# A change to a kernel

A Trainium2 kernel in Tile for eight cores. Each change is traced through the code before it is run; then its result is given, and at the end why.

## The inputs

From the reference program:

~~~python
kernel_name = 'mk_seq_preln_d1_jaxref_r4_5f5f25'
~~~

The reference program's inputs, by name, type and shape, before any split over the cores:

~~~text
L0_attn_x: bfloat16 [4, 512, 512]
L0_attn_W_in: bfloat16 [2048, 512]
L0_attn_conv_w: bfloat16 [1024, 1, 4]
L0_attn_conv_b: bfloat16 [1024]
L0_attn_W_out: bfloat16 [512, 1024]
L0_attn_W_mlp1: bfloat16 [2048, 512]
L0_attn_W_mlp2: bfloat16 [512, 2048]
L0_ffn_gate_w: bfloat16 [16, 512]
L0_ffn_gate_b: bfloat16 [16]
L0_ffn_w1: bfloat16 [16, 352, 512]
L0_ffn_b1: bfloat16 [16, 352]
L0_ffn_w2: bfloat16 [16, 512, 352]
L0_ffn_b2: bfloat16 [16, 512]
L0_ffn_w3: bfloat16 [16, 352, 512]
L0_ffn_b3: bfloat16 [16, 352]
L0_ffn_ws1: bfloat16 [704, 512]
L0_ffn_bs1: bfloat16 [704]
L0_ffn_ws2: bfloat16 [512, 704]
L0_ffn_bs2: bfloat16 [512]
L0_ffn_ws3: bfloat16 [704, 512]
L0_ffn_bs3: bfloat16 [704]
~~~

## The kernel

This version passes the check below.

~~~python
from contextlib import ExitStack
import ml_dtypes
import numpy as np
import concourse.bass as bass
from concourse import mybir
from concourse.kernels.custom_comms.operand import DstId, remote_transfer
from concourse.libnrt import PhysicalAddress, get_dma_mask_from_physical, logical_to_physical_core_id
BF = mybir.dt.bfloat16
F32 = mybir.dt.float32
I32 = mybir.dt.int32
AF = mybir.ActivationFunctionType
ALU = mybir.AluOpType
ACT = mybir.EngineType.Activation
DVE = mybir.EngineType.DVE
PE = mybir.EngineType.PE
POOL = mybir.EngineType.Pool
SP = mybir.EngineType.SP
P = 128
D = 512
T = 256
E = 16
H = 352
HS = 704
EPS = 1e-5
SLOTS = 6 * T
TABW = P + T + 2 * E + 4 + P + 1
PAD = 32
FIX = 8
def input_shard_spec():
    return {}
def kernel(tc, ins, outs):
    nc = tc.nc
    x_in = ins["L0_attn_x"][:].rearrange("b t d -> (b t) d")
    w_in = ins["L0_attn_W_in"]
    conv_w = ins["L0_attn_conv_w"]
    conv_b = ins["L0_attn_conv_b"]
    w_out = ins["L0_attn_W_out"]
    w_m1 = ins["L0_attn_W_mlp1"]
    w_m2 = ins["L0_attn_W_mlp2"]
    w1f = ins["L0_ffn_w1"][:].rearrange("e h d -> (e h) d")
    w3f = ins["L0_ffn_w3"][:].rearrange("e h d -> (e h) d")
    w2f = ins["L0_ffn_w2"][:].rearrange("e d h -> (e d) h")
    out = outs[0]
    ident_d = nc.inline_tensor(np.eye(P).astype(ml_dtypes.bfloat16), name="ident_tab")
    tab = np.zeros((P, TABW), np.float32)
    tab[:, 0:P] = np.triu(np.ones((P, P)))
    tab[:, P : P + T] = np.arange(1, T + 1)[None, :]
    tab[0:E, P + T : P + T + E] = np.triu(np.ones((E, E)), 1)
    tab[0:E, P + T + E : P + T + 2 * E] = np.eye(E)
    c0 = P + T + 2 * E
    for e in range(FIX, E):
        tab[e, c0 + (e - FIX) // 2] = 1.0
        tab[e, c0 + 4 + P] = (e - FIX) // 2
        for p in range(96):
            if p % E >= FIX and (p % E) // 2 == e // 2:
                tab[e, c0 + 4 + p] = 1.0
    place = np.zeros((P, 6), np.float32)
    place[:, 1] = np.arange(P) + 1
    for p in range(96):
        if p % E >= FIX:
            place[p, 0:2] = 2, p - p % E + FIX + p % 2 + 1
            place[p, 2:] = (np.arange(4) - (p % E - FIX) // 2) / 8
    place_d = nc.inline_tensor(place, name="place_tab")
    tab_d = nc.inline_tensor(tab.astype(ml_dtypes.bfloat16), name="route_tab")
    mask_d = nc.inline_tensor(
        np.repeat((np.arange(8) % 2).astype(np.float32)[:, None], 4, axis=1), name="halo_tab"
    )
    pid = nc.scalar.partition_id()
    with ExitStack() as st:
        const = st.enter_context(tc.sbuf_pool(name="const", bufs=1))
        wa = st.enter_context(tc.sbuf_pool(name="wa", bufs=1))
        we = st.enter_context(tc.sbuf_pool(name="we", bufs=2))
        act = st.enter_context(tc.sbuf_pool(name="act", bufs=1))
        work = st.enter_context(tc.sbuf_pool(name="work", bufs=3))
        ps_acc = st.enter_context(tc.psum_pool(name="ps_acc", bufs=2))
        ps_mm = st.enter_context(tc.psum_pool(name="ps_mm", bufs=1))
        xt = act.tile([P, 2, D], BF, name="xt", tag="xt")
        xv = x_in[bass.ds(pid * T, T), :].rearrange("(n p) d -> p n d", p=P)
        nc.scalar.dma_start(out=xt[:, 0, :], in_=xv[:, 0, :])
        xh = act.tile([4, D], BF, name="xh", tag="xh")
        nc.scalar.dma_start(out=xh[:], in_=x_in[bass.ds((pid // 2) * 512 + 252, 4), :])
        nc.scalar.dma_start(out=xt[:, 1, :], in_=xv[:, 1, :])
        hm = const.tile([4, 1], F32, name="hm")
        nc.scalar.dma_start(out=hm[:], in_=mask_d[bass.ds(pid, 1), :].rearrange("o p -> p o"))
        ident = const.tile([P, P], BF, name="ident")
        nc.gpsimd.dma_start(out=ident[:], in_=ident_d[:, :])
        banks = [ps_mm.tile([P, 512], F32, name=f"bank{i}") for i in range(6)]
        eps = const.tile([P, 1], F32, name="eps")
        nc.vector.memset(eps[:], EPS)
        warm = const.tile([P, 1], F32, name="warm")
        nc.scalar.activation(warm[:], eps[:], AF.Sqrt)
        idle = act.tile([P, 512], BF, name="idle", tag="sq")
        nc.vector.memset(idle[:], 0.0)
        for b in banks:
            nc.vector.memset(b[:], 0.0)
        for _ in range(18):
            nc.tensor.matmul(banks[0][:], idle[:, 0:P], idle[:], start=True, stop=True)
        silu = [act.tile([P, T], BF, name=f"silu{i}") for i in range(3)]
        for b in silu:
            nc.gpsimd.memset(b[:], 0.0)
        turn = [0]
        def bank():
            turn[0] += 1
            return banks[turn[0] % 6]
        def wtile(name, cols, rows):
            return wa.tile([P, cols, rows], BF, name=name, tag=name)
        wi = wtile("wi", 16, 512)
        for hf in range(2):
            for z in range(2):
                r0 = z * 1024 + hf * 512
                b0 = hf * 8 + z * 4
                nc.sync.dma_start_transpose(out=wi[:, b0 : b0 + 4, :], in_=w_in[r0 : r0 + 512, :])
        woT = wtile("woT", 8, 512)
        nc.sync.dma_start_transpose(out=woT[:], in_=w_out[:, :])
        m1T = wtile("m1T", 4, 2048)
        nc.sync.dma_start_transpose(out=m1T[:], in_=w_m1[:, :])
        m2T = wtile("m2T", 16, 512)
        nc.sync.dma_start_transpose(out=m2T[:], in_=w_m2[:, :])
        s1T = wtile("s1T", 4, HS)
        nc.sync.dma_start_transpose(out=s1T[:], in_=ins["L0_ffn_ws1"][:, :])
        s3T = wtile("s3T", 4, HS)
        nc.sync.dma_start_transpose(out=s3T[:], in_=ins["L0_ffn_ws3"][:, :])
        s2T = wtile("s2T", 6, 512)
        nc.sync.dma_start_transpose(out=s2T[:, 0:5, :], in_=ins["L0_ffn_ws2"][:, 0:640])
        nc.sync.dma_start_transpose(out=s2T[:, 5:6, :], in_=ins["L0_ffn_ws2"][:, 576:704])
        w1h, w3h, w2h = (ins[f"L0_ffn_w{i}"][:].tensor for i in (1, 3, 2))
        def buffers(e0):
            pool, tags = (wa, ("wi", "m1T", "woT")) if e0 == 8 else (we, ("w1T", "w3T", "w2T"))
            w1t = pool.tile([P, 4, 4 * H + PAD], BF, name=f"w1T{e0}", tag=tags[0])
            w3t = pool.tile([P, 4, 4 * H + PAD], BF, name=f"w3T{e0}", tag=tags[1])
            w2t = pool.tile([P, 3, 4 * D], BF, name=f"w2T{e0}", tag=tags[2])
            return w1t, w3t, w2t
        def load_four(e0):
            w1t, w3t, w2t = buffers(e0)
            for t, wf in ((w1t, w1f), (w3t, w3f)):
                nc.sync.dma_start_transpose(out=t[:, :, 0 : 4 * H], in_=wf[e0 * H : (e0 + 4) * H, :])
                nc.gpsimd.memset(t[:, :, 4 * H :], 0.0)
            nc.sync.dma_start_transpose(
                out=w2t[:], in_=bass.AP(w2h, e0 * D * H, [[H, 4 * D], [1, 3 * P]])
            )
            return [(w1t, w3t, w2t, j) for j in range(4)]
        def load_pairs(e0, pairs):
            w1t, w3t, w2t = buffers(e0)
            for j, g in zip((0, 2), pairs):
                lead = PAD if j == 0 else 0
                c0 = PAD + j * H
                for t, wh in ((w1t, w1h), (w3t, w3h)):
                    rows = bass.AP(wh, (FIX * H - lead) * D, [[2 * H * D, 4], [D, 2 * H + lead], [1, D]])
                    nc.sync.dma_start_transpose(
                        out=t[:, :, c0 - lead : c0 + 2 * H],
                        in_=rows[bass.ds(g, 1)].rearrange("o r d -> (o r) d"),
                    )
                rows = bass.AP(w2h, FIX * D * H - PAD, [[2 * D * H, 4], [H, 2 * D], [1, 3 * P]])
                nc.sync.dma_start_transpose(
                    out=w2t[:, :, j * D : (j + 2) * D],
                    in_=rows[bass.ds(g, 1)].rearrange("o r h -> (o r) h"),
                )
            return [(w1t, w3t, w2t, j) for j in range(4)]
        mv = act.tile([P, 3, 2], F32, name="mv")
        st6 = act.tile([P, 3, 6], F32, name="st6")
        nc.vector.memset(mv[:], 1.0)
        rows = const.tile([P, P], BF, name="rows")
        nc.vector.memset(rows[:], 0.0)
        minus_half = const.tile([P, 1], F32, name="minus_half")
        nc.vector.memset(minus_half[:], -0.5)
        sa = act.tile([P, 3], F32, name="sa")
        sb = act.tile([P, 3], F32, name="sb")
        sc = act.tile([P, 3], F32, name="sc")
        r1 = act.tile([P, 3], F32, name="r1")
        def stats(c, src, parts):
            nc.vector.bn_stats(out=st6[0:parts, c, :], in_=src)
            nc.vector.bn_aggr(out=mv[0:parts, c, :], in_=st6[0:parts, c, :])
        def roots(cs):
            nc.scalar.activation(sb[:, cs], mv[:, cs, 1], AF.Sqrt)
            nc.scalar.activation(sa[:, cs], mv[:, cs, 1], AF.Sqrt, bias=eps[:])
        def scales(cs):
            nc.vector.scalar_tensor_tensor(
                out=sc[:, cs], in0=sa[:, cs], scalar=float(1e-12 / np.sqrt(D)), in1=sb[:, cs],
                op0=ALU.mult, op1=ALU.max,
            )
            nc.vector.reciprocal(sc[:, cs], sc[:, cs])
        def flip(dst, src, kparts=P):
            bv = bank()[:].bitcast(BF)
            tp = bv[:, 0:512].rearrange("p (k t) -> p k t", k=4)
            for k in range(4):
                nc.tensor.transpose(
                    tp[:, k, 0:kparts], src[0:kparts, k * P : (k + 1) * P], ident[0:kparts, 0:kparts]
                )
            nc.vector.tensor_copy(dst, tp[:, :, 0:kparts])
        hT = act.tile([P, 4, T + 4], BF, name="hT", tag="hT")
        def first_h(n):
            h = work.tile([P, D], BF, name="h", tag="a1")
            nc.vector.tensor_scalar(
                out=h[:], in0=xt[:, n, :], scalar1=mv[:, 2 * n, 0:1], scalar2=sc[:, 2 * n : 2 * n + 1],
                op0=ALU.subtract, op1=ALU.mult,
            )
            return h
        rows_c = const.tile([8, P], BF, name="rows_c")
        nc.scalar.dma_start(out=rows_c[:], in_=conv_b[:].rearrange("(i p) -> i p", p=P))
        cwb = const.tile([P, 8, 4], BF, name="cwb")
        nc.scalar.dma_start(out=cwb[:], in_=conv_w[:].rearrange("(i p) o k -> p i (o k)", p=P))
        cw = const.tile([P, 8, 4], F32, name="cw")
        biasC = const.tile([P, 8], F32, name="biasC")
        hh = act.tile([4, D], BF, name="hh", tag="hh")
        with tc.manual_schedule(engines={DVE, ACT, PE}):
            stats(0, xt[:, 0, :], P)
            stats(1, xh[:], 4)
            roots(slice(0, 2))
            stats(2, xt[:, 1, :], P)
            scales(slice(0, 2))
            nc.vector.tensor_tensor(out=sc[0:4, 1:2], in0=sc[0:4, 1:2], in1=hm[:], op=ALU.mult)
            h0 = first_h(0)
            nc.vector.tensor_scalar(
                out=hh[:], in0=xh[:], scalar1=mv[0:4, 1, 0:1], scalar2=sc[0:4, 1:2],
                op0=ALU.subtract, op1=ALU.mult,
            )
            flip(hT[:, :, 4 : 4 + P], h0)
            flip(hT[:, :, 0:4], hh, 4)
            roots(slice(2, 3))
            nc.scalar.activation(warm[:], sa[:, 2:3], AF.Silu)
            nc.vector.tensor_copy(cw[:], cwb[:])
            bv = bank()[:].bitcast(BF)
            nc.tensor.transpose(bv[:, 0:8], rows_c[:], ident[0:8, 0:8])
            nc.vector.tensor_copy(biasC[:], bv[:, 0:8])
        scales(slice(2, 3))
        flip(hT[:, :, 4 + P : 4 + T], first_h(1))
        for bi, b in enumerate((ins["L0_ffn_b1"], ins["L0_ffn_b3"])):
            for i in range(3):
                r0 = bi * 48 + i * E
                hi, lo = min((i + 1) * P, H), max(i * P - PAD, 0)
                nc.gpsimd.dma_start(out=rows[r0 : r0 + FIX, 0 : hi - i * P], in_=b[0:FIX, i * P : hi])
                nc.gpsimd.dma_start(
                    out=rows[r0 + FIX : r0 + E, lo - i * P + PAD :], in_=b[FIX:E, lo : (i + 1) * P - PAD]
                )
        for bi, b in enumerate((ins["L0_ffn_bs1"], ins["L0_ffn_bs3"])):
            r0 = 96 + bi * 6
            nc.gpsimd.dma_start(
                out=rows[r0 : r0 + 5, :], in_=b[0:640].rearrange("(i p) -> i p", p=P)
            )
            nc.gpsimd.dma_start(
                out=rows[r0 + 5 : r0 + 6, :], in_=b[576:704].rearrange("(i p) -> i p", p=P)
            )
        gw = const.tile([E, D], BF, name="gw")
        nc.gpsimd.dma_start(out=gw[:], in_=ins["L0_ffn_gate_w"][:, :])
        gbb = const.tile([P, E], BF, name="gbb")
        nc.gpsimd.dma_start(
            out=gbb[:], in_=ins["L0_ffn_gate_b"][:].rearrange("(o e) -> o e", o=1).broadcast_to([P, E])
        )
        b2e = const.tile([E + 1, D], BF, name="b2e")
        nc.gpsimd.dma_start(out=b2e[0:E, :], in_=ins["L0_ffn_b2"][:, :])
        nc.gpsimd.dma_start(
            out=b2e[E : E + 1, :], in_=ins["L0_ffn_bs2"][:].rearrange("(o d) -> o d", o=1)
        )
        rt = const.tile([P, TABW], BF, name="rt")
        nc.gpsimd.dma_start(out=rt[:], in_=tab_d[:, :])
        tri, iota1, tab16 = rt[:, 0:P], rt[:, P : P + T], rt[0:E, P + T : P + T + 2 * E]
        c0 = P + T + 2 * E
        in_pair, same_pair, pair_no = rt[0:E, c0 : c0 + 4], rt[0:E, c0 + 4 : c0 + 4 + P], rt[0:E, c0 + 4 + P :]
        place_t = const.tile([P, 6], F32, name="place_t")
        nc.gpsimd.dma_start(out=place_t[:], in_=place_d[:, :])
        keep = const.tile([P, 2], F32, name="keep")
        nc.vector.memset(keep[:], 1.0)
        nc.vector.memset(keep[96:P, 0:1], 0.0)
        nc.vector.memset(keep[0:32, 1:2], 0.0)
        ones = const.tile([P, P], BF, name="ones")
        nc.vector.memset(ones[:], 1.0)
        biasT = const.tile([P, P], F32, name="biasT")
        y0 = act.tile([P, 2, D], F32, name="y0", tag="ya")
        sx = act.tile([P, 8, T], BF, name="sx", tag="sxg")
        g = act.tile([P, 8, T], BF, name="g")
        diag = act.tile([P, 32, P], BF, name="diag", tag="diag")
        def taps(i):
            for j in range(4):
                nc.vector.tensor_scalar(
                    out=diag[:, i * 4 + j, :], in0=ident[:], scalar1=cw[:, i, j : j + 1], scalar2=None,
                    op0=ALU.mult,
                )
        def xpart(i, n):
            pm = bank()
            for ii in range(2):
                c0 = ((i + ii) % 4) * P
                b0 = (i // 4) * 8
                for k in range(4):
                    nc.tensor.matmul(
                        pm[:, ii * 256 : ii * 256 + P + 4], wi[:, b0 + k, c0 : c0 + P],
                        hT[:, k, n * P : n * P + P + 4], start=(k == 0), stop=(k == 3),
                    )
            xs = work.tile([P, 2, P + 4], BF, name="xs", tag="xs")
            src = pm[:].rearrange("p (a t) -> p a t", a=2)[:, :, 0 : P + 4]
            if n == 0:
                nc.scalar.activation(xs[:], src, AF.Copy)
            else:
                nc.vector.tensor_copy(xs[:], src)
            return xs
        def conv(hf, n, xss):
            pc = bank()
            for ii in range(4):
                i = hf * 4 + ii
                for j in range(4):
                    nc.tensor.matmul(
                        pc[:, ii * P : (ii + 1) * P], diag[:, i * 4 + j, :],
                        xss[ii // 2][:, ii % 2, 1 + j : 1 + j + P], start=(j == 0), stop=(j == 3),
                    )
                nc.scalar.activation(
                    sx[:, i, n * P : (n + 1) * P], pc[:, ii * P : (ii + 1) * P], AF.Silu,
                    bias=biasC[:, i : i + 1],
                )
        def zpart(hf, n):
            pm = bank()
            for ii in range(4):
                for k in range(4):
                    nc.tensor.matmul(
                        pm[:, ii * P : (ii + 1) * P], wi[:, hf * 8 + 4 + k, ii * P : (ii + 1) * P],
                        hT[:, k, 4 + n * P : 4 + (n + 1) * P], start=(k == 0), stop=(k == 3),
                    )
            sz = work.tile([P, 4, P], BF, name="sz", tag="a1")
            nc.scalar.activation(sz[:].rearrange("p a t -> p (a t)"), pm[:], AF.Silu)
            return sz
        def gate(hf, n, sz):
            tok = slice(n * P, (n + 1) * P)
            nc.vector.tensor_tensor(
                out=g[:, hf * 4 : hf * 4 + 4, tok], in0=sx[:, hf * 4 : hf * 4 + 4, tok], in1=sz[:], op=ALU.mult
            )
        def win(n):
            for hf in range(2):
                xss = []
                for i in range(0, 4, 2):
                    if n == 0:
                        taps(4 * hf + i)
                        taps(4 * hf + i + 1)
                    xss.append(xpart(4 * hf + i, n))
                sz = zpart(hf, n)
                conv(hf, n, xss)
                gate(hf, n, sz)
        nb = act.tile([P, 2], F32, name="nb")
        x2 = act.tile([P, 2, D], F32, name="x2")
        ss2 = act.tile([P, 2], F32, name="ss2")
        h2T = act.tile([P, 4, T], BF, name="h2T", tag="h2T")
        def wout(n):
            pa = ps_acc.tile([P, 512], F32, name="pa", tag="acc")
            for k in range(8):
                nc.tensor.matmul(
                    pa[:], g[:, k, n * P : (n + 1) * P], woT[:, k, :], start=(k == 0), stop=(k == 7)
                )
            nc.vector.tensor_tensor(out=x2[:, n, :], in0=pa[:], in1=y0[:, n, :], op=ALU.add)
            sq = act.tile([P, D], BF, name="sq", tag="sq")
            nc.scalar.activation(sq[:], x2[:, n, :], AF.Square, accum_out=ss2[:, n : n + 1])
            s1 = ss2[:, n : n + 1]
            nc.vector.tensor_scalar_max(s1, s1, 1e-24)
            nc.gpsimd.tensor_tensor(out=s1, in0=s1, in1=minus_half[:], op=ALU.pow)
            h = work.tile([P, D], BF, name="h", tag="a1")
            nc.vector.tensor_scalar(
                out=h[:], in0=x2[:, n, :], scalar1=s1, scalar2=float(np.sqrt(D)),
                op0=ALU.mult, op1=ALU.mult,
            )
            nc.vector.tensor_tensor(out=x2[:, n, :], in0=x2[:, n, :], in1=xt[:, n, :], op=ALU.add)
            return h
        r = act.tile([P, 16, T], BF, name="r", tag="diag")
        def mlp1(n):
            for i in range(0, 16, 4):
                pm = bank()
                for ii in range(4):
                    c0 = (i + ii) * P
                    for k in range(4):
                        nc.tensor.matmul(
                            pm[:, ii * P : (ii + 1) * P], m1T[:, k, c0 : c0 + P],
                            h2T[:, k, n * P : (n + 1) * P], start=(k == 0), stop=(k == 3),
                        )
                rv = r[:, i : i + 4, n * P : (n + 1) * P]
                pv = pm[:].rearrange("p (a t) -> p a t", a=4)
                if (i // 4) % 2 == 0 or n == 0:
                    nc.scalar.activation(rv, pv, AF.Relu)
                else:
                    nc.vector.tensor_scalar_max(rv, pv, 0.0)
        xo = act.tile([P, 2, D], F32, name="xo", tag="ya")
        xn = act.tile([P, 2, D], BF, name="xn", tag="hT")
        st2 = act.tile([P, 2, 6], F32, name="st2")
        mv2 = act.tile([P, 2, 2], F32, name="mv2")
        r2 = act.tile([P, 2], F32, name="r2")
        def mlp2(n, mid=None):
            pa = ps_acc.tile([P, 512], F32, name="pa", tag="acc")
            for k in range(16):
                if k == 13 and mid:
                    mid()
                nc.tensor.matmul(
                    pa[:], r[:, k, n * P : (n + 1) * P], m2T[:, k, :],
                    start=(k == 0), stop=(k == 15),
                )
            nc.vector.tensor_tensor(out=xo[:, n, :], in0=pa[:], in1=x2[:, n, :], op=ALU.add)
            nc.vector.bn_stats(out=st2[:, n, :], in_=xo[:, n, :])
            nc.vector.bn_aggr(out=mv2[:, n, :], in_=st2[:, n, :])
            s1 = r2[:, n : n + 1]
            nc.vector.tensor_scalar_add(s1, mv2[:, n, 1:2], EPS)
            nc.gpsimd.tensor_tensor(out=s1, in0=s1, in1=minus_half[:], op=ALU.pow)
            nc.vector.tensor_scalar(
                out=xn[:, n, :], in0=xo[:, n, :], scalar1=mv2[:, n, 0:1], scalar2=s1,
                op0=ALU.subtract, op1=ALU.mult,
            )
        win(0)
        nc.vector.reciprocal(r1[:], sa[:])
        nc.vector.scalar_tensor_tensor(
            out=nb[:], in0=mv[:, 0:3:2, 0], scalar=-1.0, in1=r1[:, 0:3:2], op0=ALU.mult, op1=ALU.mult
        )
        for n in range(2):
            nc.scalar.activation(
                y0[:, n, :], xt[:, n, :], AF.Identity, bias=nb[:, n : n + 1], scale=r1[:, 2 * n : 2 * n + 1]
            )
        h0 = wout(0)
        win(1)
        flip(h2T[:, :, 0:P], h0)
        mlp1(0)
        h1 = wout(1)
        mlp2(0, lambda: flip(h2T[:, :, P:T], h1))
        gwT = const.tile([P, 4, E], BF, name="gwT")
        flip(gwT[:], gw, E)
        bv = bank()[:].bitcast(BF)
        nc.tensor.transpose(bv[:, 0:P], rows[:], ident[:])
        nc.vector.tensor_copy(biasT[:], bv[:, 0:P])
        gb = const.tile([P, E], F32, name="gb")
        nc.vector.tensor_copy(gb[:], gbb[:])
        mlp1(1)
        xnT = act.tile([P, 4, T], BF, name="xnT", tag="h2T")
        flip(xnT[:, :, 0:P], xn[:, 0, :])
        mlp2(1)
        cext = act.tile([P, 2, E + 1], F32, name="cext")
        nc.vector.memset(cext[:], 1.0)
        cbf = act.tile([P, 2, E + 1], BF, name="cbf")
        cT = act.tile([E + 1, T], BF, name="cT", tag="sq")
        msk = act.tile([P, 2, E], BF, name="msk")
        q = act.tile([P, 2, E], F32, name="q")
        cnt = act.tile([E, 1], BF, name="cnt")
        cntp = act.tile([E, 4], BF, name="cntp")
        ni = act.tile([1, 2 * E], I32, name="ni")
        ex = act.tile([P, 2, E], F32, name="ex")
        bi = act.tile([P, 2, E], F32, name="bi")
        m8 = act.tile([P, 2, 8], F32, name="m8")
        nm = act.tile([P, 2], F32, name="nm")
        sm = act.tile([P, 2], F32, name="sm")
        pg = bank()
        def logits(n):
            for k in range(4):
                nc.tensor.matmul(
                    pg[:, n * E : (n + 1) * E], xnT[:, k, n * P : (n + 1) * P], gwT[:, k, :],
                    start=(k == 0), stop=(k == 3),
                )
        def router():
            pv = pg[:, 0 : 2 * E].rearrange("p (n e) -> p n e", n=2)
            nc.vector.reduce_max(nm[:], pv, axis=mybir.AxisListType.X)
            nc.vector.tensor_scalar_mul(nm[:], nm[:], -1.0)
            yield
            for n in range(2):
                nc.scalar.activation(
                    ex[:, n, :], pv[:, n, :], AF.Exp, bias=nm[:, n : n + 1], accum_out=sm[:, n : n + 1]
                )
            yield
            nc.vector.reciprocal(sm[:], sm[:])
            for n in range(2):
                nc.vector.scalar_tensor_tensor(
                    out=bi[:, n, :], in0=ex[:, n, :], scalar=sm[:, n : n + 1], in1=gb[:],
                    op0=ALU.mult, op1=ALU.add,
                )
            for n in range(2):
                nc.vector.max(m8[:, n, :], bi[:, n, :])
            for n in range(2):
                nc.vector.tensor_scalar(
                    out=msk[:, n, :], in0=bi[:, n, :], scalar1=m8[:, n, 5:6], scalar2=None, op0=ALU.is_ge
                )
        def weights():
            for n in range(2):
                nc.vector.scalar_tensor_tensor(
                    out=cext[:, n, 0:E], in0=ex[:, n, :], scalar=sm[:, n : n + 1], in1=msk[:, n, :],
                    op0=ALU.mult, op1=ALU.mult,
                )
            nc.vector.tensor_copy(cbf[:], cext[:])
        def positions(mid):
            pq = bank()
            nc.tensor.matmul(pq[0:E, 64:65], msk[:, 0, :], ones[:, 0:1], start=True, stop=False)
            nc.tensor.matmul(pq[0:E, 64:65], msk[:, 1, :], ones[:, 0:1], start=False, stop=True)
            nc.vector.tensor_copy(cnt[:], pq[0:E, 64:65])
            mid()
            nc.vector.tensor_scalar(
                out=cntp[:], in0=in_pair, scalar1=pq[0:E, 64:65], scalar2=None, op0=ALU.mult
            )
            nc.tensor.matmul(pq[:, 0:E], tri, msk[:, 0, :], start=True, stop=True)
            nc.tensor.matmul(pq[:, E : 2 * E], tri, msk[:, 1, :], start=True, stop=False)
            nc.tensor.matmul(pq[:, E : 2 * E], ones[:], msk[:, 0, :], start=False, stop=True)
            nc.tensor.matmul(pq[0:1, 128 : 128 + 2 * E], cnt[:], tab16, start=True, stop=True)
            nc.tensor.matmul(pq[:, 192:196], ones[0:E, :], cntp[:], start=True, stop=True)
            nc.tensor.matmul(pq[:, 196:197], same_pair, cnt[:], start=True, stop=True)
            nc.vector.tensor_tensor(
                out=q[:], in0=pq[:, 0 : 2 * E].rearrange("p (n e) -> p n e", n=2), in1=msk[:], op=ALU.mult
            )
            nc.vector.tensor_scalar_max(ni[0:1, E : 2 * E], pq[0:1, 128 + E : 128 + 2 * E], 1.0)
            nc.vector.tensor_scalar_min(ni[0:1, 0:E], pq[0:1, 128 : 128 + E], float(SLOTS))
            return pq
        gs = act.tile([P, 6, T], BF, name="gs", tag="sxg")
        SOFF = (0, 128, 256, 384, 512, 576)
        def shared1_mm(i, n, pm, wj):
            wt = (s1T, s3T)[wj]
            for ii in range(2):
                o = SOFF[i + ii]
                c0 = wj * 256 + ii * P
                for k in range(4):
                    nc.tensor.matmul(
                        pm[:, c0 : c0 + P], wt[:, k, o : o + P],
                        xnT[:, k, n * P : (n + 1) * P], start=(k == 0), stop=(k == 3),
                    )
        def shared1_silu(i, n, pm, ii):
            nc.scalar.activation(
                gs[:, i + ii, n * P : (n + 1) * P], pm[:, ii * P : (ii + 1) * P], AF.Silu,
                bias=biasT[:, 96 + i + ii : 97 + i + ii],
            )
        def shared1_mul(i, n, pm, ii):
            gv = gs[:, i + ii, n * P : (n + 1) * P]
            nc.vector.scalar_tensor_tensor(
                out=gv, in0=pm[:, 256 + ii * P : 384 + ii * P],
                scalar=biasT[:, 102 + i + ii : 103 + i + ii], in1=gv, op0=ALU.add, op1=ALU.mult,
            )
        def shared1(i, n, dve=True):
            pm = bank()
            for wj in range(2):
                shared1_mm(i, n, pm, wj)
            for ii in range(2):
                shared1_silu(i, n, pm, ii)
            if dve:
                for ii in range(2):
                    shared1_mul(i, n, pm, ii)
            return pm
        acc = []
        def shared2(n, ks):
            if ks[0] == 0:
                acc.append(ps_acc.tile([P, 512], F32, name="pa", tag="acc"))
            for k in ks:
                r0 = 64 if k == 5 else 0
                nc.tensor.matmul(
                    acc[n][:], gs[r0:, k, n * P : (n + 1) * P], s2T[r0:, k, :], start=(k == 0), stop=False
                )
        def bias2(n):
            nc.tensor.matmul(acc[n][:], cT[:, n * P : (n + 1) * P], b2e[:], start=False, stop=False)
        experts = load_four(0) + load_four(4)
        yo = act.tile([P, 2, D], BF, name="yo", tag="xt")
        ypk_t = wa.tile([P, 4, SLOTS + T], BF, name="ypk", tag="m2T")
        ypk = [ypk_t[:, 2 * i : 2 * i + 2] for i in range(2)]
        pcw = act.tile([P, 2, SLOTS + T], BF, name="pcw", tag="diag")
        def widths(eng, e0, two):
            regs = [eng.alloc_register(f"cnt_{eng.engine.name}_{e0 + j}") for j in range(4)]
            eng.load(regs, (ni if e0 < FIX else ns)[0:1, E + e0 : E + e0 + 4])
            eng.move_shape([eng.shape_register(e0 + j) for j in range(4)], [[(1, rg)] for rg in regs])
            if two:
                eng.move_shape(
                    [eng.shape_register(E + e0 + j) for j in range(4)], [[(1, rg), (T, 2)] for rg in regs]
                )
        def dy(eng, ap, e):
            return ap.shape_from_register(eng.shape_register(e))
        def onehot(e):
            pe = work.tile([P, 2, T], BF, name="pe", tag="a1")
            for n in range(2):
                qe = (q[:, n] if e < FIX else qcs[:, n])[:, e : e + 1]
                nc.vector.tensor_scalar(
                    out=pe[:, n, :], in0=iota1, scalar1=qe, scalar2=None, op0=ALU.is_equal
                )
            return pe
        off = []
        load4 = act.tile([P, 5], F32, name="load4")
        ahead = act.tile([P, 4], F32, name="ahead")
        pos = act.tile([P, 1], F32, name="pos")
        perm = act.tile([P, P], BF, name="perm")
        later = act.tile([E, E], BF, name="later")
        ns = act.tile([1, 3 * E], I32, name="ns")
        qbf = act.tile([P, 2, E], BF, name="qbf")
        qT = act.tile([E, T], BF, name="qT", tag="xh")
        qcs = act.tile([P, 4, E], F32, name="qcs")
        biasS = act.tile([P, P], F32, name="biasS", tag="hh")
        def ranks():
            nc.vector.tensor_copy(load4[:], pq[:, 192:197])
            nc.vector.scalar_tensor_tensor(
                out=ahead[:], in0=load4[:, 0:4], scalar=load4[:, 4:5], in1=place_t[:, 2:6],
                op0=ALU.subtract, op1=ALU.is_gt, accum_out=pos[:],
            )
            nc.vector.tensor_scalar(
                out=pos[:], in0=pos[:], scalar1=place_t[:, 0:1], scalar2=place_t[:, 1:2],
                op0=ALU.mult, op1=ALU.add,
            )
            nc.vector.tensor_scalar(
                out=perm[:], in0=iota1[:, 0:P], scalar1=pos[:], scalar2=None, op0=ALU.is_equal
            )
            nc.vector.tensor_scalar(
                out=later[:], in0=iota1[0:E, 0:E], scalar1=pos[0:E, :], scalar2=None, op0=ALU.is_gt
            )
        def sorted_row():
            b = bank()
            nc.tensor.matmul(b[0:1, 0:E], cnt[:], later[:], start=True, stop=True)
            nc.tensor.matmul(b[0:1, E : 2 * E], cnt[:], perm[0:E, 0:E], start=True, stop=True)
            nc.tensor.matmul(b[0:1, 2 * E : 3 * E], pair_no, perm[0:E, 0:E], start=True, stop=True)
            nc.vector.tensor_scalar_min(ns[0:1, 2 * E :], b[0:1, 2 * E : 3 * E], 3.0)
            nc.vector.tensor_scalar_min(ns[0:1, 0:E], b[0:1, 0:E], float(SLOTS))
            nc.vector.tensor_scalar_max(ns[0:1, E : 2 * E], b[0:1, E : 2 * E], 1.0)
        def sorted_flip():
            bv = bank()[:].bitcast(BF)
            for n in range(2):
                nc.tensor.transpose(bv[0 : E + 1, n * P : (n + 1) * P], cbf[:, n, :], ident[:])
                nc.tensor.transpose(bv[0:E, T + n * P : T + (n + 1) * P], qbf[:, n, :], ident[:])
            nc.vector.tensor_copy(cT[:], bv[0 : E + 1, 0:T])
            nc.vector.tensor_copy(qT[:], bv[0:E, T : 2 * T])
        def sorted_columns():
            b = bank()
            for m, t in enumerate((qT, cT)):
                for n in range(2):
                    c0 = (2 * m + n) * E
                    nc.tensor.matmul(
                        b[:, c0 : c0 + E], t[0:E, n * P : (n + 1) * P], perm[0:E, 0:E], start=True, stop=True
                    )
            nc.tensor.matmul(b[:, P : 2 * P], rows[:], perm[:], start=True, stop=True)
            nc.vector.tensor_copy(qcs[:].rearrange("p a e -> p (a e)"), b[:, 0 : 4 * E])
            nc.vector.tensor_copy(biasS[:], b[:, P : 2 * P])
        def pack_weights(e, at):
            for n in range(2):
                qe = (q[:, n] if e < FIX else qcs[:, n])[:, e : e + 1]
                ce = (cext[:, n] if e < FIX else qcs[:, 2 + n])[:, e : e + 1]
                nc.gpsimd.tensor_scalar(
                    out=pcw[:, n, bass.ds(at, T)], in0=iota1, scalar1=qe, scalar2=ce,
                    op0=ALU.is_equal, op1=ALU.mult,
                )
        def gather(e, pe):
            xg = work.tile([P, 4, T], BF, name="xg", tag="xg")
            for kk in range(2):
                pm = bank()
                for k2 in range(2):
                    k = kk * 2 + k2
                    for n in range(2):
                        nc.tensor.matmul(
                            dy(nc.tensor, pm[:, k2 * T : (k2 + 1) * T], e), xn[:, n, k * P : (k + 1) * P],
                            dy(nc.tensor, pe[:, n, :], e), start=(n == 0), stop=(n == 1),
                        )
                nc.scalar.activation(
                    dy(nc.scalar, xg[:, kk * 2 : kk * 2 + 2, :].rearrange("p a t -> p (a t)"), E + e),
                    dy(nc.scalar, pm[:], E + e), AF.Copy,
                )
            return xg
        def hidden(e, xg):
            w1T, w3T, _, j = experts[e]
            ge = work.tile([P, 3, T], BF, name="ge", tag="ge")
            bias = biasT if e < FIX else biasS
            for i in range(3):
                o = i * P
                c1, c3 = i * 16 + e, 48 + i * 16 + e
                pm = bank()
                for wj, wt in enumerate((w1T, w3T)):
                    for k in range(4):
                        nc.tensor.matmul(
                            dy(nc.tensor, pm[:, wj * T : (wj + 1) * T], e),
                            wt[:, k, j * H + o : j * H + o + P],
                            dy(nc.tensor, xg[:, k, :], e), start=(k == 0), stop=(k == 3),
                        )
                s = silu[i]
                nc.scalar.activation(
                    dy(nc.scalar, s[:], e), dy(nc.scalar, pm[:, 0:T], e), AF.Silu,
                    bias=bias[:, c1 : c1 + 1],
                    scale=keep[:, 0:1] if i == 2 and e < FIX else keep[:, 1:2] if i == 0 and e >= FIX else 1.0,
                )
                nc.vector.scalar_tensor_tensor(
                    out=ge[:, i, :], in0=pm[:, T : 2 * T], scalar=bias[:, c3 : c3 + 1],
                    in1=s[:], op0=ALU.add, op1=ALU.mult,
                )
            return ge
        def second(e, ge):
            _, _, w2T, j = experts[e]
            for kk in range(2):
                pm = bank()
                for k2 in range(2):
                    c0 = j * D + (kk * 2 + k2) * P
                    for i in range(3):
                        nc.tensor.matmul(
                            dy(nc.tensor, pm[:, k2 * T : (k2 + 1) * T], e), w2T[:, i, c0 : c0 + P],
                            dy(nc.tensor, ge[:, i, :], e), start=(i == 0), stop=(i == 2),
                        )
                dst = ypk[kk][:, :, bass.ds(off[e], T)]
                src = pm[:].rearrange("p (a t) -> p a t", a=2)
                if kk == 0 and e >= E - 2:
                    nc.vector.tensor_copy(dst, src)
                else:
                    nc.scalar.activation(dst, src, AF.Copy)
        def lift_weights(j, bv, c0):
            for n in range(2):
                nc.tensor.transpose(
                    bv[:, c0 + n * P : c0 + (n + 1) * P], pcw[:, n, j * P : (j + 1) * P], ident[:]
                )
        def lift_rows(j, bv, c0):
            for k in range(4):
                nc.tensor.transpose(
                    bv[:, c0 + k * P : c0 + (k + 1) * P], ypk[k // 2][:, k % 2, j * P : (j + 1) * P], ident[:]
                )
        def lift(j, both):
            bv = bank()[:].bitcast(BF)
            so = work.tile([P, 6 * P], BF, name="so", tag="so")
            lift_weights(j, bv, 512)
            lift_rows(j, bv, 0)
            if both:
                nc.vector.tensor_copy(so[:, 0:512], bv[:, 0:512])
                nc.scalar.activation(so[:, 512:768], bv[:, 512:768], AF.Copy)
            else:
                nc.vector.tensor_copy(so[:], bv[:, 0 : 6 * P])
            return so[:, 512:768], so[:, 0:512]
        def scatter(so, n, final):
            wts, rows_ = so
            nc.tensor.matmul(acc[n][:], wts[:, n * P : (n + 1) * P], rows_, start=False, stop=final)
        def regs(e0):
            widths(nc.tensor, e0, False)
            widths(nc.scalar, e0, True)
            off.extend(
                nc.values_load_multi_w_load_instructions(
                    (ni if e0 < FIX else ns)[0:1, e0 : e0 + 4], engines=(DVE, ACT), min_val=0, max_val=SLOTS,
                    skip_runtime_bounds_check_because="offsets are clamped to [0, SLOTS] where they are computed",
                )[1]
            )
        pes, xgs, ges = [], [], []
        lifted = 0
        waiting = []
        lw = None
        def last_weights(j0):
            bv = bank()[:].bitcast(BF)
            m = SLOTS // P - j0
            lw = work.tile([P, 3 * T], BF, name="lw", tag="so")
            for i in range(m):
                lift_weights(j0 + i, bv, i * T)
            nc.scalar.activation(lw[:, 0 : m * T], bv[:, 0 : m * T], AF.Copy)
            return lw
        def step(e, mid=None):
            nonlocal lifted, lw
            spread = SLOTS // 4 * max(0, (e - 1 - FIX) // 2)
            upto = max(0, SLOTS - T * (E + 1 - e), spread) // P
            if e < E - 1:
                upto = min(upto, lifted + 2)
            if e % 4 == 2 and e + 2 < E:
                regs(e + 2)
            if e + 1 < E:
                xgs.append(gather(e + 1, pes[e + 1]))
            if e < E:
                ges.append(hidden(e, xgs[e]))
            if mid:
                mid()
            for so in waiting:
                for n in range(2):
                    scatter(so, n, False)
            sos = [lift(j, e + 3 >= E) for j in range(lifted, upto)]
            lifted = upto
            if e >= 1:
                second(e - 1, ges[e - 1])
            if e == E - 1:
                lw = last_weights(upto)
                second(e, ges[e])
            waiting[:] = sos
            if e + 3 < E:
                pes.append(onehot(e + 3))
        order = ExitStack()
        order.enter_context(tc.manual_schedule(engines={PE, ACT, DVE, POOL}))
        logits(0)
        pa0 = shared1(0, 0, dve=False)
        pb0 = shared1(2, 0, dve=False)
        for ii in range(2):
            shared1_mul(0, 0, pa0, ii)
        pc0 = bank()
        shared1_mm(4, 0, pc0, 0)
        flip(xnT[:, :, P:T], xn[:, 1, :])
        shared1_mm(4, 0, pc0, 1)
        logits(1)
        shared1_mul(2, 0, pb0, 0)
        parts = router()
        next(parts)
        shared1_mul(2, 0, pb0, 1)
        next(parts)
        next(parts, None)
        pa1 = bank()
        for wj in range(2):
            shared1_mm(0, 1, pa1, wj)
        pb1 = bank()
        for wj in range(2):
            shared1_mm(2, 1, pb1, wj)
        for ii in range(2):
            shared1_silu(4, 0, pc0, ii)
        for ii in range(2):
            shared1_silu(0, 1, pa1, ii)
        pq = positions(lambda: shared2(0, range(0, 2)))
        for ii in range(2):
            shared1_silu(2, 1, pb1, ii)
        pes.append(onehot(0))
        for ii in range(2):
            shared1_mul(4, 0, pc0, ii)
        pes.append(onehot(1))
        weights()
        nc.vector.tensor_copy(qbf[:], q[:])
        shared2(0, range(2, 4))
        regs(0)
        xgs.append(gather(0, pes[0]))
        for ii in range(2):
            shared1_mul(0, 1, pa1, ii)
        for ii in range(2):
            shared1_mul(2, 1, pb1, ii)
        ranks()
        pes.append(onehot(2))
        step(0)
        sorted_row()
        sorted_flip()
        pairs = nc.values_load_multi_w_load_instructions(
            ns[0:1, 2 * E + FIX : 3 * E : 2], engines=(SP,), min_val=0, max_val=3,
            skip_runtime_bounds_check_because="pair numbers are below 4 where they are computed",
        )[1]
        experts += load_pairs(8, pairs[0:2]) + load_pairs(12, pairs[2:4])
        every_t = wa.tile([P, 2, 8, D], BF, name="every", tag="wi")
        every = [every_t[:, n] for n in range(2)]
        def pack_four(e0):
            poff = nc.values_load_multi_w_load_instructions(
                (ni if e0 < FIX else ns)[0:1, e0 : e0 + 4], engines=(POOL,), min_val=0, max_val=SLOTS,
                skip_runtime_bounds_check_because="offsets are clamped to [0, SLOTS] where they are computed",
            )[1]
            for j in range(4):
                pack_weights(e0 + j, poff[j])
        pack_four(0)
        pack_four(4)
        step(1)
        sorted_columns()
        pack_four(8)
        pack_four(12)
        shared2(0, range(4, 6))
        step(2)
        step(3, lambda: shared1(4, 1))
        shared2(1, range(0, 3))
        step(4)
        shared2(1, range(3, 6))
        step(5)
        bias2(0)
        bias2(1)
        for e in range(6, E - 1):
            step(e)
        of = out[:].rearrange("b t d -> (b t) d").rearrange("(r n p) d -> p r n d", r=8, p=P)
        nc.gpsimd.memset(every_t[:].rearrange("p n r d -> p (n r d)").bitcast(F32), 0.0)
        with tc.collective(
            replica_groups=[list(range(8))], shared_outs=[every_t[:]], sems=2
        ) as cc:
            step(E - 1)
            for so in waiting:
                for n in range(2):
                    scatter(so, n, False)
            sos = []
            for i, j in enumerate(range(lifted, SLOTS // P)):
                bv = bank()[:].bitcast(BF)
                lift_rows(j, bv, 0)
                so = work.tile([P, 512], BF, name="so", tag="xg")
                if i == 1:
                    nc.scalar.activation(so[:], bv[:, 0:512], AF.Copy)
                else:
                    nc.vector.tensor_copy(so[:], bv[:, 0:512])
                sos.append((lw[:, i * T : (i + 1) * T], so[:]))
            for n in range(2):
                for i, so in enumerate(sos):
                    scatter(so, n, i == len(sos) - 1)
                nc.vector.tensor_tensor(out=yo[:, n, :], in0=acc[n][:], in1=xo[:, n, :], op=ALU.add)
            order.close()
            for arm in tc.SwitchCoreId([POOL], n=256):
                rank, src = arm.logical % 8, arm.pa.phys
                dst = logical_to_physical_core_id(arm.logical - rank, arm.node_id_4, trn_type="TRN2")
                to = PhysicalAddress.from_phys(dst)
                if not rank:
                    cc.wait_entry_barrier(synchronizes=[every_t[:]])
                for n in range(2):
                    if rank:
                        cc.remote_dma_fused([
                            remote_transfer(
                                dst_ids=[DstId(rid=to.rid, pnc=to.pnc)],
                                dma_engine_mask=get_dma_mask_from_physical(src, dst),
                                remote_sem=cc.sems[n].sem, src=yo[:, n, :], dst=every[n][:, rank, :],
                            )
                        ])
                    else:
                        chip = [
                            logical_to_physical_core_id(arm.logical + k, arm.node_id_4, trn_type="TRN2")
                            for k in range(1, 8)
                        ]
                        total = sum(bin(get_dma_mask_from_physical(c, src)).count("1") for c in chip)
                        cc.wait_inc(cc.sems[n], total, acquire=[every[n]])
        nc.scalar.dma_start(out=of[:, 0], in_=yo[:])
        for n in range(2):
            nc.sync.dma_start(out=of[:, 1:8, n, :], in_=every[n][:, 1:8])
~~~

## The check

Each version is built for the chip and then run in the instruction-level simulator with its race detector on. The run must end, and the outputs must be finite and agree with the reference within bounds. A version can fail by a data race, a semaphore race, a deadlock, NaN or inf, wrong values, a read of memory that it has not written, or a refusal by the build. The simulator fills memory that was never written with NaN and refuses most reads of bytes that still belong to an earlier tile. Tile gives a tile its slot at its first write; tiles of one tag take their slots in the order in which the code first writes them, while other ready work may be reordered; a deadlock over slots is found when the kernel is built. The race detector takes semaphore waits and drains, with what follows from them, as order. Queue order serves between TensorE's matmuls and transposes, except in the row-tile case below; on another engine it does not order a compute instruction's write after an earlier compute instruction's read, whatever the distance. It also counts as data races, when nothing orders them, two engines on one PSUM bank and 32-partition quadrant, reads included; two matmuls from different row tiles of one tiling mode into one bank and quadrant; and two Pool instructions in which different Q7 cores both read or both write the same 16 partitions, the cores being counted from each operand's start partition. A wait on an engine's compute instruction covers its earlier compute instructions. Most reads of SBUF or PSUM bytes last written under another tensor's name are refused, padding included.

## Change 1, to the kernel above

~~~diff
--- before.py
+++ after.py
@@ -720,7 +720,7 @@
         def last_weights(j0):
             bv = bank()[:].bitcast(BF)
             m = SLOTS // P - j0
-            lw = work.tile([P, 3 * T], BF, name="lw", tag="so")
+            lw = work.tile([P, 3 * T], BF, name="lw", tag="xg")
             for i in range(m):
                 lift_weights(j0 + i, bv, i * T)
             nc.scalar.activation(lw[:, 0 : m * T], bv[:, 0 : m * T], AF.Copy)
@@ -735,19 +735,20 @@
                 regs(e + 2)
             if e + 1 < E:
                 xgs.append(gather(e + 1, pes[e + 1]))
+            for so in waiting:
+                for n in range(2):
+                    scatter(so, n, False)
             if e < E:
                 ges.append(hidden(e, xgs[e]))
             if mid:
                 mid()
-            for so in waiting:
-                for n in range(2):
-                    scatter(so, n, False)
+            if e == E - 2:
+                lw = last_weights(9)
             sos = [lift(j, e + 3 >= E) for j in range(lifted, upto)]
             lifted = upto
             if e >= 1:
                 second(e - 1, ges[e - 1])
             if e == E - 1:
-                lw = last_weights(upto)
                 second(e, ges[e])
             waiting[:] = sos
             if e + 3 < E:
@@ -845,7 +846,7 @@
             for i, j in enumerate(range(lifted, SLOTS // P)):
                 bv = bank()[:].bitcast(BF)
                 lift_rows(j, bv, 0)
-                so = work.tile([P, 512], BF, name="so", tag="xg")
+                so = work.tile([P, 512], BF, name="so", tag="so")
                 if i == 1:
                     nc.scalar.activation(so[:], bv[:, 0:512], AF.Copy)
                 else:
~~~

### Trace

1. The hunks in order.
   - `last_weights`: tile `lw` [P, 768] BF (1536 B) moves from tag "so" to tag "xg".
   - `step`: the scatters of `waiting` (PE into `acc[0]`, `acc[1]`) move ahead of `hidden(e)` and `mid()`. `last_weights` moves from step 15, argument `upto`, to step 14, argument 9, ahead of the lifts. One `bank()` turn moves with it.
   - Tail: the three `so` tiles [P, 512] (1024 B) move from tag "xg" to tag "so".

2. Is the constant 9 what `upto` was? At e=15, `spread` = 384·max(0, 6//2) = 1152, and 1536 − 256·2 = 1024. So `upto` = 1152//128 = 9, with no cap since e is not below E-1. The tail loop runs `range(lifted, 12)` = 9, 10, 11 and reads `lw[:, i*T : (i+1)*T]` for i = 0..2. `last_weights(9)` gives m = 3 and fills all 768 columns. The indices agree.

3. Lift counts.
   - e=10: 0.
   - e=11: spread 384 gives 3, capped at 2, tiles j0, j1.
   - e=12: 3, one tile.
   - e=13: spread 768 gives 6, capped at 5, two tiles.
   - e=14: 6, one tile.
   - e=15: 9, three tiles.
   That is nine "so" tiles, numbered 0 to 8.

4. Can tag "so" (3 slots) lock up? Tile 3 (step 13) needs tile 0, scattered in step 12. Tile 5 (step 14) needs tile 2, scattered in step 13. Tiles 6, 7, 8 (step 15) need 3, 4 (scattered in step 14) and 5 (scattered at the front of step 15). Tail tiles 9, 10, 11 need 6, 7, 8, and `for so in waiting:` stands before the tail copies. Every release precedes its claimant in code order. The old placement made `lw` a tenth tile ahead of the scatters of tile 6; that forward dependence is now gone.

5. Can tag "xg" lock up? xg0 precedes step 0, and step e makes xg(e+1). Step 14 first writes xg15 (number 15, slot 0), then `lw` (number 16, slot 1). Slot 1 held xg13, whose last reader is `hidden(13)` in step 13. xg14 sits in slot 2 and xg15 in slot 0, both undisturbed. Nothing later claims the tag, so no tile waits for the slot that `lw` keeps to the last scatter. The slot sizes remain 2048 B and 1536 B, so space is unchanged.

6. Is `pcw` complete at step 14? The reads cover columns 1152 to 1535. `pack_four(8)` and `pack_four(12)` precede step 2 in the code, and no later instruction writes `pcw`. The transposes take their wait on those Pool writes, and Pool's `every_t` memset comes later, so nothing circular forms. `lift_weights` reads neither `ypk` nor `off`, so experts 14 and 15 need not be finished.

7. Do the moved scatters read anything unwritten or disturb accumulation? They read `so` from the previous step, written by DVE and perhaps ACT, a tracked dependence. The first nonempty `waiting` enters step 12; `mid` exists only in step 3, and both `shared2(1, ...)` calls and `bias2` are finished before step 6. The `start=True` of each acc bank stays ahead, and `scatter(..., final)` stays last. Only matmuls into other banks change relative place.

8. Does the shifted bank rotation expose stale data? `hidden` reads the full `pm[:, T : 2 * T]` while its matmuls write only the counted width, so old bank contents do get read. All banks were memset. Transposed weights viewed as fp32 take their exponent from a finite bf16 upper half, so they stay finite. `second` reads `ge` through `dy(..., e)`, so such columns never enter a product that counts. The uncounted columns of `second`'s own output go to `ypk` past the expert's count, where the next expert overwrites them or they lie past 1536.

9. A bank conflict around `lw`? Its transposes are followed directly by the ACT copy, and the next users of that bank wait through the tile's tracked accesses. The Trainium skill's PSUM page asks for a guard per bank and quadrant; the banks stay separate whole-bank tiles. A 1- or 2-byte transpose clears bits as `first_mm` does, yet no accumulation is open in a rotating bank there. 768 bf16 columns are 1536 B, within 2 KiB.

10. Names and the collective: `nonlocal lifted, lw` covers the step-14 assignment, and the tail reads that `lw`. It is written before the `tc.collective` block and read inside it, as `acc` and `xo` are. Operands and engines are otherwise the same: ACT reads PSUM and writes SBUF.

11. Weighing: no fault was found. The riskiest new access is the long-lived `lw` in an "xg" slot; it closes with `xgs.append(gather(e + 1, pes[e + 1]))` being guarded by `if e + 1 < E`, so no xg tile follows it. The forecast is a pass.

Verdict before the run: it passes the check (chance of passing: 94 in 100).

### Result

The version passed the check.

## Why change 1 passed

A near version deadlocked:

~~~text
concourse.bass_interp.DeadlockException: Deadlock detected!
Tile so_2320 (needed by I-2321, InstTensorCopy from kernel.py::853) is waiting for a slot of tag 'xg' of pool 'work' (bufs=3); all of that tag's slots are held by lw_2175, so_2308, so_2314.
If the tiles on a line above must be live at the same time, raise bufs= for their tag or give some of them another tag.
Core 0, ins I-2324, InstMatmult from kernel.py::706 deadlocked waiting for instruction I-2321, InstTensorCopy from kernel.py::853 to complete in instruction I-2324
Core 0, ins I-2325, InstTensorTensor from kernel.py::858 deadlocked waiting for instruction I-2324, InstMatmult from kernel.py::706 to complete in instruction I-2325
[cut]
~~~

From that version to this one:

~~~diff
--- before.py
+++ after.py
@@ -847,5 +847,5 @@
                 bv = bank()[:].bitcast(BF)
                 lift_rows(j, bv, 0)
-                so = work.tile([P, 512], BF, name="so", tag="xg")
+                so = work.tile([P, 512], BF, name="so", tag="so")
                 if i == 1:
                     nc.scalar.activation(so[:], bv[:, 0:512], AF.Copy)
~~~

The place most easily broken is the tail. `for i, j in enumerate(range(lifted, SLOTS // P)):` makes three `so` tiles, j = 9, 10, 11, before any tail scatter. The scatters run n = 0 over all three, then n = 1, so even the first tile stays held until after the third has been used. `lw` is read by every one of these scatters and must be live too: four tiles in all.

Pool `work` has `bufs=3` per tag. With `lw` under "xg", the tail line `so = work.tile([P, 512], BF, name="so", tag="so")` splits the four: one in "xg", three in "so". The three "so" slots come free because the lifted tiles of step 15 are scattered by `for so in waiting:` before the tail.

The near version kept `tag="xg"` on that tail line. Its message shows the slots held by `lw_2175`, `so_2308` and `so_2314`, while `so_2320` waits. Matmul I-2324 waits for the copy I-2321 that would fill `so_2320`; it likely is the n = 0 scatter of the third tile, behind which, in the manual TensorE order, stand the n = 1 scatters that would free a slot. The rule, at most `bufs` live tiles per tag, comes from the code and the message.

On a chip. No chip run of this version is shown, and a pass in the simulator leaves that open.

The trace in hindsight. The forecast was right. Steps 4 and 5 decided it: tail tiles 9, 10, 11 take the slots of 6, 7, 8, already scattered, and `lw` as xg number 16 takes xg13's slot with nothing after it. The recount gives 2, 1, 2, 1 and 3 lifts in steps 11 to 15, nine in all, and three tail tiles. Step 11 credits only `if e + 1 < E`; the tail's new tag is equally needed, as step 5's "Nothing later claims the tag" implies. The pass settles, for the simulator, the early read of `pcw` and the stale bank columns. No step rested on left-out lines.

To carry over. When a long-lived tile moves to another tag, count it together with the other tiles of that tag that must be live at the same time. Here `lw` and three tail tiles could not share three slots.
